# A change to a kernel

A Trainium2 kernel in Tile. Each change is traced through the code before it is run; then its result is given, and at the end why.

## The inputs

From the reference program:

~~~python
kernel_name = 'mk_cond_resid_d1_seqx_r2_c37050'
_drawn_inputs = setup_inputs
def setup_inputs(seed: int=0):
    np.random.seed(seed)
    _w = jnp.asarray
    def _rec_inputs():
        import jax
        import jax.numpy as jnp
        _rk = jax.random.key(seed)
        x = 7.22e-05 + 1 * jax.random.normal(jax.random.fold_in(_rk, 1), (8, 512, 1024), jnp.float32)
        _lenS = 512 - jax.random.randint(jax.random.fold_in(_rk, 7), (8,), 0, max(1, 512 // 4) + 1, jnp.int32)
        _lenS2 = 512 - jax.random.randint(jax.random.fold_in(_rk, 8), (8,), 0, max(1, 512 // 4) + 1, jnp.int32)
        cond_2048 = jax.random.bernoulli(jax.random.fold_in(_rk, 11), 0.5063, (8, 1024)).astype(jnp.float32)
        return (x, cond_2048)
    x, cond_2048 = _rec_inputs()
    def _L0_cond_setup():
        import jax, jax.numpy as jnp
        import numpy as np
        NH = 8
        NEG = -1e+30
        key = jax.random.key(seed)
        k1, k2, k3, k4 = jax.random.split(key, 4)
        B, D, T = (4, 512, 1024)
        x = jax.random.normal(k1, (B, D, T), dtype=jnp.float32)
        mask = jax.random.randint(k2, (B, T), 0, 2).astype(jnp.float32)
        lim = float(np.sqrt(6.0 / (D + D)))
        Wq = jax.random.uniform(k3, (D, D), dtype=jnp.float32, minval=-lim, maxval=lim)
        Wo = jax.random.uniform(k4, (D, D), dtype=jnp.float32, minval=-lim, maxval=lim)
        return {'x': x, 'mask': mask, 'Wq': Wq, 'Wo': Wo}
    _L0_cond_all = _L0_cond_setup()
    _L0_cond_in = {k: v for k, v in _L0_cond_all.items() if k in ('Wq', 'Wo')}
    del _L0_cond_all
    return {'x': x, 'cond_2048': cond_2048, 'L0_cond_Wq': _L0_cond_in['Wq'], 'L0_cond_Wo': _L0_cond_in['Wo']}
def setup_inputs(seed=0):
    import zlib
    import numpy as np
    out = dict(_drawn_inputs(seed))
    spreads = {}
    factors = {}
    for name, (base, spread) in spreads.items():
        noise = np.random.default_rng([zlib.crc32(name.encode()), seed]).standard_normal(out[name].shape)
        drawn = base * np.exp(spread * noise) if base else spread * noise
        out[name] = jnp.asarray(drawn.astype(out[name].dtype))
    for name, factor in factors.items():
        out[name] = (out[name] * factor).astype(out[name].dtype)
    return out
~~~

## The kernel

This version passes the check below. Parts that the changes do not touch are left out, as marked.

~~~python
import math
from collections import defaultdict, deque
from contextlib import ExitStack
import concourse.bass as bass
import concourse.tile as tile
from concourse import mybir
from concourse.masks import make_identity
from concourse._compat import with_exitstack
F32 = mybir.dt.float32
I32 = mybir.dt.int32
BF16 = mybir.dt.bfloat16
AF = mybir.ActivationFunctionType
ALU = mybir.AluOpType
AX = mybir.AxisListType
PSUM = bass.MemoryType.PSUM
DRAM = bass.MemoryType.DRAM
NH = 8
NEG = -1e30
BIG = 3.0e38
Q = 32
SHORT = 536
LONG = 576
TINY = 1e-26
@with_exitstack
def attention_of_all_tokens(ctx, tc, x, mask, out, ident, wqT, woT):
    nc = tc.nc
    B, D, T = x.shape
    P = 128
    DK = D // NH
    SCALE = 1.0 / math.sqrt(DK)
    ND = D // P
    NT = T // P
    NB = 512
    NN = T // NB
    G = NB // P
    A = P // Q
    sb = ctx.enter_context(tc.tile_pool(name="gsb", bufs=2))
    ps = ctx.enter_context(tc.tile_pool(name="gps", bufs=2, space=PSUM))
    dr = ctx.enter_context(tc.tile_pool(name="gdr", bufs=2, space=DRAM))
    def bank(name):
        return ps.tile([P, NB], F32, tag="t", name=name, bufs=4)
    xs, cqs, ncs, npens = {}, {}, {}, {}
    def load_batch(b):
        xs[b] = []
        for c in range(ND):
            xt = sb.tile([P, T], F32, tag="x", name=f"x_{b}_{c}", bufs=ND)
            nc.sync.dma_start(xt, x[b, c * P : (c + 1) * P, :])
            xs[b].append(xt)
    def load_mask(b):
        cq = sb.tile([P, NT], F32, tag="cq", name=f"cq_{b}")
        with nc.allow_non_contiguous_dma(reason="a column of the mask"):
            nc.sync.dma_start(cq, mask[b].rearrange("(t p) -> p t", p=P))
        n = sb.tile([P, NB], F32, tag="nc", name=f"nc_{b}")
# ... lines 54 to 59 left out
        npen = sb.tile([P, T], F32, tag="npen", name=f"npen_{b}")
# ... lines 61 to 64 left out
    def prep_tasks(b, pr):
        nm = f"{b}_{pr}"
        qT = sb.tile([P, T], F32, tag="qT", name=f"qT_{nm}", bufs=1)
        def project(n):
# ... lines 69 to 81 left out
            for h in range(2):
                rows = slice(h * DK, (h + 1) * DK)
                q2 = sb.tile([P, T], F32, tag="q2", name=f"q2_{nm}_{h}", bufs=3)
# ... lines 85 to 87 left out
                k2 = sb.tile([P, NB], F32, tag="k2", name=f"k2_{nm}_{h}", bufs=3)
                nc.gpsimd.tensor_tensor(k2, q2[:, 0:NB], ncs[b], ALU.mult)
                q2s[b, pr, h], k2s[b, pr, h] = q2, k2
        def values():
            v = sb.tile([P, T], F32, tag="v", name=f"v_{nm}", bufs=1)
            nc.vector.transpose(
                v.rearrange("p (j b) -> p b j", j=Q), qT.rearrange("p (b j) -> p b j", j=Q)
            )
            vds[b, pr] = dr.tile([P, T], F32, tag="vd", name=f"vd_{nm}", bufs=3)
            nc.sync.dma_start(vds[b, pr], v)
        return [lambda n=n: project(n) for n in range(NN)] + [values]
    vds = {}
    def spread(b, pr, h):
        if (b, pr) not in vds:
            return
        v4 = sb.tile([P, DK, T // Q], F32, tag="v4", name=f"v4_{b}_{pr}_{h}", bufs=2)
        for a in range(A):
            nc.sync.dma_start(
                v4[a * Q : (a + 1) * Q, :, :].rearrange("i (d j) b -> i d (j b)", d=2),
                vds[b, pr][h * DK : (h + 1) * DK, :].rearrange("(d i) n -> i d n", i=Q),
            )
        v4s[b, pr, h] = v4
    es, rs, sums, ris, tes, rbs, cTs, avs = {}, {}, {}, {}, {}, {}, {}, {}
    def scores(u):
# ... lines 112 to 114 left out
        s = ps.tile([P, T], F32, tag="s", name=f"s_{nm}")
# ... lines 116 to 124 left out
        if c == 0:
            sums[b, pr, h] = sb.tile([P, NT], F32, tag="sum", name=f"sum_{nm}")
            rs[b, pr, h] = sb.tile([P, T // Q, NT, Q], F32, tag="r", name=f"r_{nm}")
        e = sb.tile([P, T], F32, tag="e", name=f"e_{nm}", bufs=3)
        least = sb.tile([P, 1], F32, tag="least", name=f"least_{nm}", bufs=4)
# ... lines 130 to 136 left out
    def turn(u):
        b, pr, h, c = u
        nc.vector.transpose(
            rs[b, pr, h][:, :, c, :], es.pop(u).rearrange("p (b j) -> p b j", j=Q)
        )
    def invert(head):
        ris[head] = sb.tile([P, NT], F32, tag="ri", name="ri_%d_%d_%d" % head)
        nc.vector.reciprocal(ris[head], sums.pop(head))
    def shares(head):
# ... lines 146 to 148 left out
        pt = bank(f"pr_{nm}")
        nc.tensor.transpose(pt[:NT, :P], ri, ident)
        rt = sb.tile([NT, P], F32, tag="rt", name=f"rt_{nm}")
        nc.scalar.copy(rt, pt[:NT, :P])
        row = dr.tile([NT, P], F32, tag="row", name=f"row_{nm}")
        nc.sync.dma_start(row, rt)
        if h == 0:
            rbs[b, pr] = sb.tile([P, T], F32, tag="rb", name=f"rb_{nm}", bufs=1)
# ... lines 157 to 160 left out
    def attend(head, part):
# ... lines 162 to 166 left out
        av = avs[head]
# ... lines 168 to 180 left out
        rows = slice(h * DK, (h + 1) * DK)
        if h == 0:
            tes[b, pr] = [
                sb.tile([P, NT, A, Q], F32, tag=f"te{m}", name=f"te{m}_{nm}", bufs=1)
                for m in range(2)
            ]
            cTs[b, pr] = [
                sb.tile([P, NB], F32, tag="cT", name=f"cT_{nm}_{n}", bufs=10) for n in range(NN)
# ... lines 189 to 208 left out
    def output(b, ec, n):
        nm = f"{b}_{ec}_{n}"
        cols = slice(n * NB, (n + 1) * NB)
        xr = sb.tile([P, NB], F32, tag="xr", name=f"xr_{nm}")
# ... lines 213 to 222 left out
        o = sb.tile([P, NB], F32, tag="o", name=f"o_{nm}")
# ... lines 224 to 226 left out
    order = [(b, pr) for b in range(B) for pr in range(ND)]
    heads = [(b, pr, h) for b, pr in order for h in range(2)]
    preps, outs = deque(), deque()
    with tc.manual_schedule():
# ... lines 231 to 236 left out
        last = None
        for i in range(len(heads) + 1):
            head = heads[i] if i < len(heads) else None
            before = heads[i - 1] if i else None
            if head:
# ... lines 242 to 246 left out
                elif pr == ND - 2 and b + 1 < B:
                    load_batch(b + 1)
                    load_mask(b + 1)
            for s in range(NT // 2):
                for c in (2 * s, 2 * s + 1):
                    if head:
                        scores((*head, c))
                    if last:
                        turn(last)
                        if last[3] == NT - 1:
                            invert(last[:3])
                    last = (*head, c) if head else None
                if s in (1, 2) and before:
                    attend(before, s - 1)
                    if s == 2 and order.index(before[:2]) + 1 < len(order):
                        spread(*order[order.index(before[:2]) + 1], before[2])
                if s in (0, 3):
                    if preps:
# ... lines 265 to 271 left out
def attention_of_kept_tokens(ctx, tc, x, mask, wq, wo, out, ident, wqT, woT, verdict, flag):
    nc = tc.nc
    B, D, T = x.shape
    P = 128
    DK = D // NH
    SCALE = 1.0 / math.sqrt(DK)
    ND = D // P
    NT = T // P
    NB = 512
    NN = T // NB
    A = P // Q
    NQ = 4
    G16 = D // Q
    TQ = T // A
    KQ = TQ // Q
    XB = 4
    GB = 6
    OB = 4
    WARM = 5
    NC = -(-LONG // P)
    LAST = NC - 1
    LP = LAST * P
    W = NC * P
    WQ = LP + DK
    R = LP + Q
    assert LP < SHORT <= LP + Q and LONG == LP + DK and DK == P // 2
    NK = KH = END = 0
    sizes, places, slots = [], [], []
    heads = [slice(h * DK, (h + 1) * DK) for h in range(2)]
    def fit_to(n):
        nonlocal NK, KH, END
        NK, KH, END = n, n // 2, n - LP
        assert 0 < END <= Q
        sizes[:] = [P] * LAST + [Q]
        places[:] = [slice(Q + c * P, Q + (c + 1) * P) for c in range(LAST)] + [slice(0, Q)]
        slots[:] = [slice(c * P, (c + 1) * P) for c in range(LAST)] + [slice(NK - Q, NK)]
    sb = ctx.enter_context(tc.tile_pool(name="fsb", bufs=2))
    ps = ctx.enter_context(tc.tile_pool(name="fps", bufs=2, space=PSUM))
    dr = ctx.enter_context(tc.tile_pool(name="fdr", bufs=2, space=DRAM))
    keep = ctx.enter_context(tc.tile_pool(name="keep", bufs=1))
    within = keep.tile([P, Q], F32, name="within")
    key = keep.tile([P, NC], F32, name="key")
    kept = keep.tile([P, B], F32, name="kept")
    origin = keep.tile([P, NT], I32, name="origin")
    block_origin = keep.tile([P, B, KQ], I32, name="block_origin")
    pads = keep.tile([P, B, NC], F32, name="pads")
    pens = keep.tile([P, B, NC], F32, name="pens")
    blanks = keep.tile([P, B, NC], F32, name="blanks")
    low = keep.tile([P, 2, LAST], F32, name="low")
    lowest = keep.tile([P, Q], F32, name="lowest")
    sums = [keep.tile([P, 2, NC], F32, name=f"sums_{i}") for i in range(2)]
    ris = [keep.tile([P, Q], F32, name=f"ris_{i}") for i in range(2)]
    turned = keep.tile([B * A, KQ, B * A], F32, name="turned")
    tick = keep.tile([1, 1], F32, name="tick")
    mark_of = keep.tile([1, 1], F32, name="mark_of")
    seen = {}
    ranks = dr.tile([B * A, TQ], F32, name="ranks", bufs=1)
    first_ranks = dr.tile([A, TQ], F32, name="first_ranks", bufs=1)
    rows_of_x = [dr.tile([T + 1, D], F32, name=f"xd_{b}", bufs=1) for b in range(B)]
    def bank(name, tag="t"):
        return ps.tile([P, NB], F32, tag=tag, name=name, bufs=2)
    weights = {}
    xs, xbars, xins, xcs, searches = {}, {}, {}, {}, {}
    stores = [[], []]
    homes_of_x = [keep.tile([P, G16, TQ], F32, name=f"x_{i}") for i in range(XB)]
    for b in range(B):
        xs[b] = homes_of_x[b % XB]
    def by_quarter(t, a):
        return t.rearrange("(g f) (a n) -> a f g n", f=Q, a=A)[a]
    def load_half(b, r):
        cols = slice(r * TQ // 2, (r + 1) * TQ // 2)
        for a in range(A):
            nc.sync.dma_start(
                xs[b][a * Q : (a + 1) * Q, :, cols], by_quarter(x[b], a)[:, :, cols]
            )
    def turn(b, i):
        n = TQ // NQ
        xt = sb.tile([P, n // Q, D], F32, tag="xt", name=f"xt_{b}_{i}", bufs=2)
        nc.vector.transpose(
            xt.rearrange("p k (g f) -> p k g f", f=Q),
            xs[b][:, :, i * n : (i + 1) * n].rearrange("p g (k t) -> p k g t", t=Q),
        )
        def store():
            to = rows_of_x[b][:T, :].rearrange("(p k) c -> p k c", p=P)
            nc.sync.dma_start(to[:, i * n // Q : (i + 1) * n // Q, :], xt)
        stores[1].append(store)
    first = homes_of_x[XB - 1].rearrange("p (d r) n -> p d (r n)", d=ND)
    def load_first():
        for r in range(2):
            cols = slice(r * T // 2, (r + 1) * T // 2)
            for d in range(ND):
                nc.sync.dma_start(first[:, d, cols], x[0, d * P : (d + 1) * P, cols])
    def turn_first():
        for a in range(A):
            tag, bufs = ("e", 4) if a > 1 else ("xt", 2)
            xt = sb.tile([P, 2, D], F32, tag=tag, name=f"xt_0_{a}", bufs=bufs)
            for r in range(2):
                pt = bank(f"x_{a}_{r}", ("t", "av")[r])
                at = a * TQ + r * P
                for d in range(ND):
                    nc.tensor.transpose(
                        pt[:, d * P : (d + 1) * P], first[:, d, at : at + P], ident
                    )
                (nc.scalar.copy, nc.vector.tensor_copy)[r](xt[:, r, :], pt)
                nc.sync.dma_start(rows_of_x[0][at : at + P, :], xt[:, r, :])
    def add_first(d):
        if d == 0:
            xbars[0] = sb.tile([P, ND], F32, tag="xbar", name="xbar_0")
        nc.vector.tensor_reduce(xbars[0][:, d : d + 1], first[:, d, :], axis=AX.X, op=ALU.add)
    def end_rows(b):
        nc.gpsimd.dma_start(rows_of_x[b][T : T + 1, :], seen["zero"])
    def add_features(b, i):
        if i == 0:
            xbars[b] = sb.tile([P, G16], F32, tag="xbar", name=f"xbar_{b}")
        cols = slice(i * ND, (i + 1) * ND)
        nc.vector.tensor_reduce(xbars[b][:, cols], xs[b][:, cols, :], axis=AX.X, op=ALU.add)
    def place_ranks(b):
        rank = sb.tile([P, T], F32, tag="rank", name=f"rank_{b}", bufs=1)
        found = sb.tile([P, NC], F32, tag="found", name=f"found_{b}")
        if b:
            source = sb.tile([P, NC], I32, tag="source", name=f"source_{b}")
        else:
            source = keep.tile([P, NC], I32, name="source_0")
        searches[b] = rank, found, source
    def load_ranks(b, queue=None):
        place_ranks(b)
        of = ranks[b * A : (b + 1) * A, :] if b else first_ranks
        (queue or nc.sync).dma_start(
            searches[b][0], of.rearrange("a n -> (a n)").partition_broadcast(P)
        )
    def search(b, i, by_sign=False):
        rank, found, source = searches[b]
        junk = sb.tile([P, T], BF16, tag="junk", name=f"junk_{b}_{i}", bufs=1)
        col = slice(i, i + 1)
        n = T - i * P
        if by_sign:
# ... lines 408 to 423 left out
    def hold(at):
        if at:
            pair, c = at
            e = es[pair, c]
            nc.gpsimd.tensor_copy(tick, e[0:1, 0, 0, 0:1] if c < LAST else e[0:1, 0, 0:1])
    def gather(b, i, at=None):
# ... lines 430 to 433 left out
        xin = sb.tile([P, D], F32, tag="xin", name=f"xin_{b}_{i}", bufs=NC)
# ... lines 435 to 441 left out
    def place_tokens(b):
        if b not in xcs:
            xcs[b] = sb.tile([P, ND, NK + 1], F32, tag="xc", name=f"xc_{b}", bufs=2)
# ... lines 445 to 449 left out
        pt = bank(f"xc_{b}_{i}", tag)
# ... lines 451 to 460 left out
    def put_mean(b):
        place_tokens(b)
        if b == 0:
            nc.vector.tensor_scalar(xcs[b][:, :, NK], xbars[0], 1.0 / T, None, ALU.mult)
            return
        pm = bank(f"mean_{b}")
        for q in range(A):
            nc.tensor.matmul(
                pm[q * Q : (q + 1) * Q, :ND], within, xbars[b][:, q::A], start=True, stop=True
            )
        nc.vector.tensor_scalar(xcs[b][:, :, NK], pm[:, :ND], 1.0 / T, None, ALU.mult)
    qTs, qms, vs, tops, biases, shares = {}, {}, {}, {}, {}, {}
    def project(pair, hf, late=False):
        b, pr = pair
        nm = f"{b}_{pr}"
        if hf == 0:
            qTs[pair] = sb.tile([P, WQ], F32, tag="qT", name=f"qT_{nm}", bufs=2)
# ... lines 478 to 491 left out
    def copy_queries(pair, hf, pq):
        qT, nm = qTs[pair], "%d_%d" % pair
        note(nc.scalar.copy(qT[:, hf * KH : (hf + 1) * KH], pq[:, :KH]))
        if hf == 1:
            nc.scalar.copy(
                qT[:, NK:WQ], pq[:, KH - (WQ - NK) : KH]
            )
            qms[pair] = sb.tile([P, 1], F32, tag="qm", name=f"qm_{nm}", bufs=4)
            nc.vector.tensor_copy(qms[pair], pq[:, KH : KH + 1])
    pqs, ended = {}, {}
    def sweep(pair, k):
        b, pr = pair
        nm = f"{b}_{pr}"
        if k == 0:
            qTs[pair] = sb.tile([P, WQ], F32, tag="qT", name=f"qT_{nm}", bufs=2)
            pqs[pair] = [bank(f"pq_{nm}_{hf}") for hf in range(2)]
        for d in range(ND):
            for r in range(2):
# ... lines 510 to 512 left out
                for h in range(2):
# ... lines 514 to 521 left out
                    if k == 1 and ended:
                        tc.add_manual_dep(mm.ins, ended.pop("by"), behind, reason="other row tiles' banks")
        if k:
            finish_queries(pair, pqs.pop(pair))
    def finish_queries(pair, pq):
        qT = qTs[pair]
        for hf in range(2):
            note(nc.scalar.copy(qT[:, hf * KH : (hf + 1) * KH], pq[hf][:, :KH]))
        nc.scalar.copy(
            qT[:, NK:WQ], pq[1][:, KH - (WQ - NK) : KH]
        )
        qms[pair] = sb.tile([P, 1], F32, tag="qm", name="qm_%d_%d" % pair, bufs=4)
        nc.vector.tensor_copy(qms[pair], pq[1][:, KH : KH + 1])
    def turn_values(pair, by=None):
        nm = "%d_%d" % pair
        qT = qTs[pair]
        v = vs[pair] = sb.tile([P, NC, P], F32, tag="v", name=f"v_{nm}", bufs=2)
# ... lines 539 to 553 left out
    def square(pair):
        sq = sb.tile([P, NC, P], F32, tag="sq", name="sq_%d_%d" % pair, bufs=1)
        nc.scalar.activation(sq, vs[pair], AF.Square)
        return sq
    def top_of(pair, sq):
        nm = "%d_%d" % pair
        lengths = sb.tile([P, 2 * NC], F32, tag="len", name=f"len_{nm}")
        nc.vector.tensor_reduce(
            lengths,
            sq.rearrange("p c (h d) -> p (c h) d", h=2),
            axis=AX.X,
            op=ALU.add,
        )
        tops[pair] = sb.tile([P, 1], F32, tag="top", name=f"top_{nm}")
        nc.vector.tensor_reduce(tops[pair], lengths, axis=AX.X, op=ALU.max)
    def bias_of(pair, first=False):
# ... lines 570 to 573 left out
        else:
            pt = ps.tile([P, 2, NB], F32, tag="s", name=f"top_{nm}")
        top = tops.pop(pair)
        m = sb.tile([P, 1], F32, tag="m", name=f"m_{nm}")
# ... lines 578 to 592 left out
        biases[pair] = sb.tile([P, NC], F32, tag="bias", name=f"bias_{nm}")
        nc.vector.tensor_scalar(biases[pair], pens[:, b, :], m, None, ALU.add)
    def blank_share(pair):
        b, pr = pair
        nm = f"{b}_{pr}"
        share = sb.tile([P, NC], F32, tag="share", name=f"share_{nm}")
        nc.scalar.activation(share, biases[pair], AF.Exp)
        nc.vector.tensor_tensor(share, share, blanks[:, b, :], ALU.mult)
        nc.vector.tensor_tensor(share, pads[:, b, :], share, ALU.subtract)
        shares[pair] = share
# ... lines 603 to 605 left out
    def note(read):
        reader[0] = reader[0] or read.ins.name
    raw, latest = {}, {}
    def products(pair, c):
        qT, nm = qTs[pair], "%d_%d_%d" % (*pair, c)
        if c < LAST:
            s = [ps.tile([P, 2, NB], F32, tag="s", name=f"s_{nm}_{h}") for h in range(2)]
# ... lines 613 to 625 left out
        else:
            s = ps.tile([P, 2, NB], F32, tag="s", name=f"s_{nm}")
# ... lines 628 to 638 left out
    def scores(pair, c):
        if (pair, c) not in raw:
            products(pair, c)
        of = raw.pop((pair, c))
        nm = "%d_%d_%d" % (*pair, c)
        acc = sums[pair[1] % 2]
        if c < LAST:
            e = sb.tile([P, 2, 2, KH], F32, tag="e", name=f"e_{nm}", bufs=4)
        else:
            e = sb.tile([P, 2, KH], F32, tag="el", name=f"el_{nm}")
# ... lines 649 to 660 left out
    def weigh(pair, c, cross):
# ... lines 662 to 666 left out
        for r in range(2):
            rows = slice(r * DK, (r + 1) * DK)
            hf = r ^ cross
            for h in range(2):
# ... lines 671 to 677 left out
                if reader[1]:
                    tc.add_manual_dep(mm.ins, reader[1], behind, reason="other row tiles' banks")
                    reader[1] = None
    def weigh_behind(pair, before, c):
        cross = c in (2, 4)
        if c == 0 and not before:
            return
        reader[1], reader[0] = reader[0] or (c != 1 and pair and latest["by"]), None
        if c == 0:
            weigh(before, LAST - 1, cross)
            weigh(before, LAST, cross)
            return
        if c > 1:
            weigh(pair, c - 2, cross)
        weigh(pair, c - 1, cross)
    def place_contexts(pair):
        cTs[pair] = sb.tile([P, NK], F32, tag="cT", name="cT_%d_%d" % pair, bufs=2 * ND - 1)
        return cTs[pair]
    def end_values(pair):
        cT = place_contexts(pair)
        for hf, av in enumerate(avs.pop(pair)):
            read = nc.scalar.copy(cT[:, hf * KH : (hf + 1) * KH], av[:, :KH])
        ended["by"] = read.ins.name
    def end_values_last(pair):
        cT = place_contexts(pair)
        for hf, av in enumerate(avs.pop(pair)):
            cols = slice(hf * KH, (hf + 1) * KH)
            nc.vector.tensor_tensor(cT[:, cols], av[:, :KH], plain[pair][:, cols], ALU.mult)
        nc.vector.tensor_copy(cT[:, NK - 1 : NK], qms.pop(pair))
    def spread(pair, inv):
        rb = sb.tile([P, W], F32, tag="rb", name="rb_%d_%d" % pair)
        rbs[pair] = rb.rearrange("p (c a j) -> p a c j", a=A, j=Q)
        plain[pair] = rb
        for at, n in ((0, LAST), (LAST, 1)):
# ... lines 712 to 722 left out
    def inverses(pair):
        b, pr = pair
        acc, ri = sums[pr % 2], ris[pr % 2]
        nc.vector.tensor_tensor(
            acc, acc, shares.pop(pair).unsqueeze(1).to_broadcast([P, 2, NC]), ALU.add
        )
        inv = ri[:, : 2 * NC].rearrange("p (h c) -> p h c", h=2)
        nc.vector.tensor_scalar(inv[:, :, :LAST], acc[:, :, :LAST], TINY, None, ALU.max)
        nc.vector.reciprocal(inv[:, :, :LAST], inv[:, :, :LAST])
        nc.vector.tensor_copy(inv[:, :, LAST], acc[:, :, LAST])
        return inv
    def keep_lowest(pair):
        acc = sums[pair[1] % 2]
        nc.vector.tensor_tensor(low, low, acc[:, :, :LAST], ALU.min)
    def invert(pair):
# ... lines 738 to 740 left out
        rt = sb.tile([P, Q], F32, tag="rt", name=f"rt_{b}_{pr}")
        nc.vector.transpose(rt, ri)
        keep_lowest(pair)
        row = dr.tile([P, Q], F32, tag="row", name=f"row_{b}_{pr}")
        nc.sync.dma_start(row, rt)
        rb = sb.tile([P, A, NC * Q], F32, tag="rb", name=f"rb_{b}_{pr}")
        for h in range(2):
            part = row.rearrange("(a q) j -> a (q j)", a=A)[:, h * NC * Q : (h + 1) * NC * Q]
            nc.sync.dma_start(rb[h * DK : (h + 1) * DK], part.partition_broadcast(DK))
        rbs[pair] = rb.rearrange("p a (c j) -> p a c j", j=Q)
    def sum_last(pair):
        rb = rbs[pair]
        end = rb[:, 0, LAST, :]
        nc.vector.tensor_tensor(end, end, rb[:, A // 2, LAST, :], ALU.add)
        nc.vector.tensor_tensor(lowest, lowest, end, ALU.min)
        nc.vector.tensor_scalar(end, end, TINY, None, ALU.max)
        nc.vector.reciprocal(end, end)
    def contexts(pair):
        sum_last(pair)
        cT, rb = cTs[pair], rbs.pop(pair)
        full = cT[:, :LP].rearrange("p (c a j) -> p a c j", a=A, j=Q)
        nc.vector.tensor_tensor(full, full, rb[:, :, :LAST, :], ALU.mult)
        nc.vector.tensor_tensor(cT[:, LP:], cT[:, LP:], rb[:, 0, LAST, :END], ALU.mult)
        nc.vector.tensor_copy(cT[:, NK - 1 : NK], qms.pop(pair))
    ods, gs = {}, {}
    def place_outputs(b):
        if b not in ods:
            ods[b] = dr.tile([R, D], F32, tag="od", name=f"od_{b}")
        return ods[b]
    def output(b, i, ahead=False):
        n = sizes[i]
        parts = P // n
        w = D // parts
        po = bank(f"po_{b}_{i}")
        for pr in range(ND):
            for j in range(parts):
                nc.tensor.matmul(
                    po[j * n : (j + 1) * n, :w],
# ... lines 779 to 784 left out
        oc = sb.tile([P, D], F32, tag="oc", name=f"oc_{b}_{i}", bufs=OB)
        made = nc.scalar.copy(oc[:, :w], po[:, :w])
        if not ahead:
            note(made)
        nc.gpsimd.dma_start(od[places[i], :].rearrange("n (j w) -> j n w", j=parts), oc[:, :w])
    partials = {}
    def begin_output(b, i, tag="t"):
        n = sizes[i]
        parts = P // n
        w = D // parts
        if tag == "t":
            po = bank(f"pa_{b}_{i}")
        else:
            po = ps.tile([P, 2, NB], F32, tag=tag, name=f"pa_{b}_{i}")[:, 0, :]
        for pr in range(ND - 1):
            for j in range(parts):
                nc.tensor.matmul(
                    po[j * n : (j + 1) * n, :w],
                    cTs[b, pr][:, slots[i]],
                    woT[:, pr, j * w : (j + 1) * w],
                    start=(pr == 0),
                    stop=(pr == ND - 2),
                )
        pa = sb.tile([P, D], F32, tag="xin", name=f"pa_{b}_{i}", bufs=NC)
        note(nc.scalar.copy(pa[:, :w], po[:, :w]))
        partials[i] = pa
    def end_output(b, i, tag):
        n = sizes[i]
        parts = P // n
        w = D // parts
        od = place_outputs(b)
        po = bank(f"po_{b}_{i}", tag)
        for j in range(parts):
            nc.tensor.matmul(
                po[j * n : (j + 1) * n, :w],
                cTs[b, ND - 1][:, slots[i]],
                woT[:, ND - 1, j * w : (j + 1) * w],
                start=True,
                stop=True,
            )
        oc = sb.tile([P, D], F32, tag="oc", name=f"oc_{b}_{i}", bufs=OB)
        nc.vector.tensor_tensor(oc[:, :w], po[:, :w], partials[i][:, :w], ALU.add)
        nc.sync.dma_start(od[places[i], :].rearrange("n (j w) -> j n w", j=parts), oc[:, :w])
    def place_blocks():
        for a in range(A):
            nc.vector.tensor_copy(
                block_origin[a * Q : (a + 1) * Q, :, :],
                turned.rearrange("t k (b a) -> t b k a", a=A)[:, :, :, a],
            )
        by_chunk = turned[:, :, (B - 1) * A : B * A].rearrange("t (h k) a -> t k a h", h=2)
        for k in range(A):
            nc.vector.tensor_copy(
                origin[k * Q : (k + 1) * Q, :].rearrange("t (a h) -> t a h", h=2),
                by_chunk[:, k, :, :],
            )
    def fetch(b, i, at):
        hold(at)
        g = sb.tile([P, D], F32, tag="g", name=f"g_{b}_{i}", bufs=GB)
        nc.gpsimd.indirect_dma_start(
            out=g,
            out_offset=None,
            in_=ods[b],
            in_offset=bass.IndirectOffsetOnAxis(ap=block_origin[:, b, i : i + 1], axis=0),
        )
        gs[b, i] = g
    def finish_block(b, i):
        whole = sb.tile([P, G16, Q], F32, tag="whole", name=f"whole_{b}_{i}", bufs=2)
        nc.vector.transpose(whole, gs.pop((b, i)).rearrange("p (g f) -> p g f", f=Q))
        part = xs[b][:, :, i * Q : (i + 1) * Q]
        nc.gpsimd.tensor_tensor(part, whole, part, ALU.add)
        n = KQ // 2
        if (i + 1) % n == 0:
            cols = slice((i + 1 - n) * Q, (i + 1) * Q)
            def store():
                for a in range(A):
                    nc.sync.dma_start(
                        by_quarter(out[b], a)[:, :, cols], xs[b][a * Q : (a + 1) * Q, :, cols]
                    )
            stores[0].append(store)
    def load_last():
        xs[B] = homes_of_x[B % XB].rearrange("p (d r) n -> p d (r n)", d=ND)
        for d in range(ND):
            nc.sync.dma_start(xs[B][:, d, :], x[B - 1, d * P : (d + 1) * P, :])
    def fetch_last(b, of):
        for i in of:
            tag, bufs = ("xin", NC) if i < NT - GB else ("g", GB)
            g = sb.tile([P, D], F32, tag=tag, name=f"g_{b}_{i}", bufs=bufs)
            rows = min(R, Q + (i // 2 + 1) * TQ)
            nc.gpsimd.indirect_dma_start(
                out=g,
                out_offset=None,
                in_=ods[b][:rows, :],
                in_offset=bass.IndirectOffsetOnAxis(ap=origin[:, i : i + 1], axis=0),
            )
            gs[b, i] = g
    def finish_tokens(b, i):
        xr = xs[B][:, :, i * P : (i + 1) * P]
        pt = bank(f"o_{b}_{i}", ("t", "av")[i % 2])
        for d in range(ND):
            cols = slice(d * P, (d + 1) * P)
            nc.tensor.transpose(pt[:, cols], gs[b, i][:, cols], ident)
        nc.vector.tensor_tensor(xr, pt.rearrange("p (d t) -> p d t", d=ND), xr, ALU.add)
        if i in (3, 5, 7):
            cols = slice((0 if i == 3 else i - 1) * P, (i + 1) * P)
            nc.sync.dma_start(
                out[b, :, cols].rearrange("(d p) t -> p d t", p=P), xs[B][:, :, cols]
            )
    def issue_stores():
        for store in stores[1]:
            store()
        stores[1] = stores[0]
        stores[0] = []
    pairs = [(b, pr) for b in range(B) for pr in range(ND)]
    def place_row(nm, e):
        weights[nm, e] = sb.tile([P, D], F32, tag="g", name=f"{nm}_{e}", bufs=GB)
    def load_row(w, nm, e):
        if (nm, e) not in weights:
            place_row(nm, e)
        nc.sync.dma_start(weights[nm, e], w[e * P : (e + 1) * P, :])
    def load_wo():
        for e in range(ND):
            load_row(wo, "wo", e)
    def turn_weights(wT, nm, d):
        pt = bank(f"{nm}_t{d}")
        for e in range(ND):
            nc.tensor.transpose(
                pt[:, e * P : (e + 1) * P], weights[nm, e][:, d * P : (d + 1) * P], ident
            )
        note(nc.scalar.copy(wT[:, d, :], pt))
    def turn_row(wT, nm, e):
        pt = bank(f"{nm}_r{e}")
        for d in range(ND):
            cols = slice(d * P, (d + 1) * P)
            nc.tensor.transpose(pt[:, cols], weights[nm, e][:, cols], ident)
        note(nc.scalar.copy(wT[:, :, e * P : (e + 1) * P], pt.rearrange("p (d f) -> p d f", d=ND)))
    def early():
        BA = B * A
        mrow = keep.tile([BA, TQ], F32, name="mrow")
        nc.sync.dma_start(mrow, mask.rearrange("b (a n) -> (b a) n", a=A))
        load_first()
        make_identity(nc, ident)
        ones = keep.tile([BA, P], F32, name="ones")
        nc.gpsimd.memset(ones, 1.0)
        upto = sb.tile([P, 3, TQ], F32, tag="e", name="upto", bufs=4)
        order = upto[:, 2, :]
        plainly = sb.tile([P, 2, TQ], F32, tag="g", name="plainly", bufs=GB)
        at = keep.tile([P, 2], F32, name="at")
        at_first = keep.tile([P, 2], F32, name="at_first")
        fold = keep.tile([P, 1], F32, name="fold")
        before = keep.tile([BA, B, A], F32, name="before")
        same = keep.tile([BA, B], F32, name="same")
        def count(t, pattern, mult):
            nc.gpsimd.iota(
                t,
                pattern=pattern,
                base=0,
                channel_multiplier=mult,
                allow_small_or_imprecise_dtypes=True,
            )
        def where(t, src, pattern, op, base, mult):
            nc.gpsimd.affine_select(
                t, src, pattern=pattern, compare_op=op, fill=0.0, base=base, channel_multiplier=mult
            )
        count(order, [[1, TQ]], 0)
        count(at_first, [[P, 2]], 1)
        count(at, [[A, 2]], KQ)
        for k in range(A):
            nc.gpsimd.memset(fold[k * Q : (k + 1) * Q, :], float(k * (1 - KQ * Q)))
        where(same, ones[:, :B], [[-A, B]], ALU.is_ge, 0, 1)
        where(same, same, [[A, B]], ALU.is_ge, A - 1, -1)
        nc.gpsimd.tensor_copy(before, same.unsqueeze(2).to_broadcast([BA, B, A]))
        where(before, before, [[A, B], [1, A]], ALU.is_gt, 0, -1)
        count(key, [[P, NC]], 1)
        for ri in ris:
            nc.gpsimd.memset(ri, 1.0)
        for h in range(2):
            nc.vector.tensor_scalar(
                plainly[:, h, :], order, at_first[:, h : h + 1], None, ALU.is_ge
            )
        totals = keep.tile([BA, 2], F32, name="totals")
        spread = sb.tile([BA, 3, TQ], F32, tag="e", name="spread", bufs=4)
        odd = spread[:, 2, :]
        nc.vector.tensor_reduce(totals[:, 0:1], mrow, axis=AX.X, op=ALU.add)
        nc.vector.tensor_tensor(odd, mrow, mrow, ALU.mult)
        nc.vector.tensor_tensor(odd, odd, mrow, ALU.not_equal)
        nc.vector.tensor_reduce(totals[:, 1:2], odd, axis=AX.X, op=ALU.add)
        nc.vector.tensor_copy(spread[:, 0:2, :], totals.unsqueeze(2).to_broadcast([BA, 2, TQ]))
        nc.vector.tensor_scalar(at, at, fold, None, ALU.add)
        for h in range(2):
            nc.vector.tensor_scalar(upto[:, h, :], order, at[:, h : h + 1], None, ALU.is_ge)
        pt = bank("mcol_t")
# ... lines 976 to 979 left out
        mcol = keep.tile([P, 2 * BA], F32, name="mcol")
# ... lines 981 to 1000 left out
        first_rank = keep.tile([A, TQ], F32, name="first_rank_row")
# ... lines 1002 to 1008 left out
        most = keep.tile([P, 2], F32, name="most")
        nc.vector.tensor_scalar(most[:, 1:2], pk[:, B : B + 1], float(T), None, ALU.mult)
        nc.vector.tensor_scalar(key[DK:P, LAST:NC], key[DK:P, LAST:NC], float(-DK), None, ALU.add)
        seen["between"] = keep.tile([P, NC], F32, name="between")
        nc.vector.tensor_scalar(seen["between"], key, 0.5, None, ALU.add)
        nc.vector.tensor_reduce(most[:, 0:1], kept, axis=AX.X, op=ALU.max)
        nc.vector.tensor_tensor(most[:, 0:1], most[:, 0:1], most[:, 1:2], ALU.add)
        nc.vector.tensor_scalar(verdict, most[:, 0:1], float(2 * T), None, ALU.min)
        nc.vector.tensor_reduce(
            within, ident.rearrange("p (a f) -> p f a", a=A), axis=AX.X, op=ALU.add
        )
        seen["zero"] = sb.tile([1, D], F32, tag="oc", name="zero", bufs=OB)
        nc.gpsimd.memset(seen["zero"], 0.0)
        end_rows(0)
        turn_first()
        pr = rank_rows("rank_t", BA, upto)
        rank = keep.tile([BA, TQ], F32, name="rank_row")
        nc.scalar.copy(rank, pr[:BA, :TQ])
        nc.scalar.copy(
            rank[:A, :].rearrange("p (t k) -> p k t", k=KQ),
            first_rank.rearrange("p (k t) -> p k t", k=KQ),
        )
        nc.gpsimd.dma_start(ranks, rank)
        seen["mrow"], seen["rank"] = mrow, rank
        for e in range(2):
            load_row(wq, "wq", e)
# ... lines 1035 to 1037 left out
        for b in range(B):
            nc.vector.tensor_scalar(pads[:, b, :], key, kept[:, b : b + 1], None, ALU.is_ge)
        nc.vector.tensor_scalar(pens, pads, NEG, None, ALU.mult)
        for i in range(NC):
            if i < ND:
                add_first(i)
            search(0, i, True)
        warm(WARM)
        turn_row(wqT, "wq", 0)
    def mark(nm, copy=None):
        pt = bank(f"mark_{nm}")
        nc.tensor.matmul(
            pt[heads[0], 0:1], ident[heads[0], heads[0]], ident[heads[0], 0:1], start=True, stop=True
        )
        note((copy or nc.vector.tensor_copy)(mark_of, pt[0:1, 0:1]))
    def warm(n, w=4):
        pt = bank("warm")[:, : w * P].rearrange("p (d f) -> p d f", d=w)
        for i in range(n):
            nc.tensor.matmul(
                pt, ident, ident.unsqueeze(1).to_broadcast([P, w, P]), start=True, stop=True
            )
    def count_blanks():
        for c in range(LAST):
            nc.vector.tensor_scalar(blanks[:, :, c], kept, -1.0, float(NK), ALU.mult, ALU.add)
        nc.vector.tensor_scalar(
            blanks[:DK, :, LAST], kept[:DK, :], -1.0, float(KH), ALU.mult, ALU.add
        )
        nc.vector.tensor_scalar(blanks[:DK, :, LAST], blanks[:DK, :, LAST], 0.0, None, ALU.max)
        nc.vector.tensor_scalar(
            blanks[DK:P, :, LAST], kept[DK:P, :], -1.0, float(NK), ALU.mult, ALU.add
        )
        nc.vector.tensor_scalar(
            blanks[DK:P, :, LAST], blanks[DK:P, :, LAST], float(KH), None, ALU.min
        )
    def place_all():
        mrow, rank = seen["mrow"], seen["rank"]
        homes = sb.tile([B * A, 2, TQ], F32, tag="oc", name="homes", bufs=OB)
        home, wrap = homes[:, 0, :], homes[:, 1, :]
        seen["home"] = home
        nc.vector.tensor_scalar(home, rank, float(-NK), None, ALU.add)
        nc.vector.tensor_tensor(
            home.rearrange("p (t k) -> p t k", k=KQ),
            home.rearrange("p (t k) -> p t k", k=KQ),
            mrow.rearrange("p (k t) -> p t k", k=KQ),
            ALU.mult,
        )
        nc.vector.tensor_scalar(home, home, float(NK - 1 + Q), None, ALU.add)
        nc.vector.tensor_scalar(wrap, home, float(R), float(-NK), ALU.is_ge, ALU.mult)
        nc.vector.tensor_tensor(home, home, wrap, ALU.add)
    def turn_places():
        nc.vector.transpose(turned, seen["home"].rearrange("p (t k) -> p k t", k=KQ))
    def plan():
        todo = defaultdict(list)
        held = {}
        def put(b, pr, c, task, *args, rank=0):
            todo[b, pr, c].append((rank, task, args))
        def squares(pair):
            held[pair] = square(pair)
        for p, (b, pr) in enumerate(pairs[:-1]):
            ahead = pairs[p + 1]
            if p:
                put(b, pr, 1, sweep, ahead, 1, rank=5)
            put(b, pr, 2, turn_values, ahead, rank=5)
            early = pr in (1, 2) or not b and pr < 3
            put(b, pr, 2 if early else 3, squares, ahead, rank=7.9 if early else 5)
            put(b, pr, 3, lambda pair: top_of(pair, held.pop(pair)), ahead, rank=0 if early else 7.9)
            put(b, pr, 4, bias_of, ahead, rank=-1 if 0 < b < B - 1 else 6.4)
            put(b, pr, 4, blank_share, ahead, rank=6.5)
        for n in range(1, B):
            b = n - 2
            if n == 1:
# ... lines 1109 to 1113 left out
                turned = [(0, 2, 2), (0, 2, 2), (0, 2, 3), (0, 2, 4), (0, 2, 4)]
            else:
                put(b, 1, 3, load_ranks, n)
                put(b, 2, 0, load_half, n, 0)
# ... lines 1118 to 1127 left out
            def rank_in(slot):
                return 4 if slot[2] == 1 else 8
            for i in range(NQ):
                put(*turns[i], turn, n, i, rank=rank_in(turns[i]))
                put(*feats[i], add_features, n, i, rank=rank_in(feats[i]))
            for i in range(NC):
                put(*finds[i], search, n, i, rank=rank_in(finds[i]))
                put(*takes[i], gather, n, i, (takes[i][:2], takes[i][2]), rank=2)
                by = nc.scalar.copy if turned[i] == (0, 2, 3) else None
                put(*turned[i], collect, n, i, "t", by, rank=5.5 if i in (0, 2) else 6.5)
            put(*mean, put_mean, n, rank=5.5)
        for b in range(B - 1):
            nxt = b + 1
            if b < B - 2:
# ... lines 1142 to 1150 left out
                ends = [(nxt + 1, *at) for at in ends]
            else:
                put(nxt, 0, 4, output, b, 0, rank=6)
                put(nxt, 1, 2, output, b, LAST, rank=6)
                put(nxt, 1, 3, output, b, 1, rank=6)
                put(nxt, 1, 4, output, b, 2, rank=6)
                put(nxt, 1, 4, output, b, 3, rank=6.2)
                slots = [(2, 0), (2, 1), (2, 2), (2, 2), (2, 3), (2, 3), (2, 4), (2, 4)]
                ends = [(2, 3), (2, 4), (2, 4), (3, 1), (3, 1), (3, 1), (3, 2), (3, 2)]
                slots = [(nxt, *at) for at in slots]
                ends = [(nxt, *at) for at in ends]
            for i in range(NT):
                put(*slots[i], fetch, b, i, (slots[i][:2], slots[i][2]), rank=3)
            for i, at in enumerate(ends):
                put(*at, finish_block, b, i, rank=8)
        last = B - 1
        put(last, 1, 3, load_last)
        for i, j in enumerate((0, 1, LAST)):
            put(last, 3, 2 + i, begin_output, last, j, rank=7)
        for d in range(ND):
            put(0, 3, 3 + d // 2, turn_weights, woT, "wo", d, rank=7)
        for at in ((0, 0), (0, 1), (last, 0)):
            put(*at, 3, mark, "%d_%d" % at, nc.scalar.copy if at == (0, 1) else None, rank=6)
        put(0, 2, 1, load_wo)
        for r in range(2):
            put(1, r, 1, load_half, 0, r, rank=8)
        for e in (2, 3):
            put(0, 0, e - 1, turn_row, wqT, "wq", e, rank=4)
        put(0, 1, 0, place_all, rank=8)
        put(0, 1, 0, turn_places, rank=8.1)
        put(0, 2, 0, place_blocks, rank=8)
        return todo
    def late(n):
# ... lines 1184 to 1192 left out
        for e in range(2, ND):
            place_row("wq", e)
        nc.gpsimd.tensor_copy(weights["wq", 2][:, 0:1], xins[0][LAST - 1][:, 0:1])
        for e in range(2, ND):
            load_row(wq, "wq", e)
# ... lines 1198 to 1200 left out
        copies = (nc.scalar.copy, nc.vector.tensor_copy)
        warm(3)
        for i in range(NC):
            collect(0, i, ("t", "av")[i % 2], copies[i % 2])
            if i < 2:
                warm(1, 2)
            if i * P + sizes[i] >= KH > i * P:
                project(pairs[0], 0)
        put_mean(0)
# ... lines 1210 to 1221 left out
        inv = None
        for p, pair in enumerate(pairs):
            b, pr = pair
            before = pairs[p - 1] if p else None
            final = p + 1 == len(pairs)
            for c in range(NC):
                scores(pair, c)
                if c == 0 and before and not final:
                    sweep(pairs[p + 1], 0)
                tasks = sorted(todo[b, pr, c], key=lambda t: t[0])
                for rank, task, args in tasks:
                    if rank < 0:
                        task(*args)
                weigh_behind(pair, before, c)
                if c == 0 and before:
                    end_values(before)
                    if final:
                        inv = inverses(before)
                    else:
                        invert(before)
                for rank, task, args in tasks:
# ... lines 1243 to 1258 left out
                issue_stores()
        last = pairs[-1]
        weigh_behind(None, last, 0)
        inv = inverses(last)
        spread(last, inv)
        begin_output(B - 1, LAST - 1, "s")
        issue_stores()
        issue_stores()
        sum_last(last)
        end_values_last(last)
        for j, i in enumerate((LAST, 0, 1)):
            end_output(B - 1, i, ("t", "av")[j % 2])
        fetch_last(B - 1, range(2))
        begin_output(B - 1, LAST - 2, "s")
        for j, i in enumerate((LAST - 1, LAST - 2)):
            end_output(B - 1, i, ("av", "t")[j])
        fetch_last(B - 1, range(2, NT))
        warm(2)
        keep_lowest(last)
        worst = sb.tile([P, 2], F32, tag="worst", name="worst")
        nc.vector.tensor_reduce(
            worst[:, 0:1], low.rearrange("p h c -> p (h c)"), axis=AX.X, op=ALU.min
        )
        nc.vector.tensor_reduce(worst[:, 1:2], lowest, axis=AX.X, op=ALU.min)
        nc.vector.tensor_tensor(worst[:, 0:1], worst[:, 0:1], worst[:, 1:2], ALU.min)
        pt = bank("worst_t")
        nc.tensor.transpose(pt[:1, :P], worst[:, 0:1], ident)
        one = sb.tile([1, 1], F32, tag="one", name="one")
        nc.vector.tensor_reduce(one, pt[:1, :P], axis=AX.X, op=ALU.min)
        nc.vector.tensor_scalar(one, one, TINY, None, ALU.is_lt)
        nc.vector.tensor_copy(flag, one)
        for i in range(NT):
            finish_tokens(B - 1, i)
            if i < NT - 1:
                warm(1, 2)
    return early, late
@with_exitstack
def turn_all_weights(ctx, tc, weights, ident):
    nc = tc.nc
    P, ND, D = weights[0][1].shape
    sb = ctx.enter_context(tc.tile_pool(name="wsb", bufs=2 * ND))
    ps = ctx.enter_context(tc.tile_pool(name="wps", bufs=2, space=PSUM))
    for k, (w, wT) in enumerate(weights):
        rows = []
        for e in range(ND):
            t = sb.tile([P, D], F32, tag="w", name=f"w_{k}_{e}")
            nc.sync.dma_start(t, w[e * P : (e + 1) * P, :])
            rows.append(t)
        for d in range(ND):
            pt = ps.tile([P, D], F32, tag="wt", name=f"wt_{k}_{d}")
            for e in range(ND):
                nc.tensor.transpose(
                    pt[:, e * P : (e + 1) * P], rows[e][:, d * P : (d + 1) * P], ident
                )
            nc.scalar.copy(wT[:, d, :], pt)
# ... lines 1314 to 1322 left out
):
    nc = tc.nc
    B, D, T = x.shape
    P = 128
    ND = D // P
    const = ctx.enter_context(tc.tile_pool(name="const", bufs=1))
    ident = const.tile([P, P], F32, name="ident")
    wqT = const.tile([P, ND, D], F32, name="wqT")
    woT = const.tile([P, ND, D], F32, name="woT")
    verdict = const.tile([P, 1], I32, name="verdict")
    flag = const.tile([1, 1], I32, name="flag")
# ... lines 1334 to 1347 left out
_INS = ['x', 'cond_2048', 'L0_cond_Wq', 'L0_cond_Wo']
_OUTS = [((8, 512, 1024), 'float32')]
def kernel(**inputs):
# ... lines 1351 to 1357 left out
    for name in _INS:
        a = _np.ascontiguousarray(inputs[name])
        arrays[f"in_{name}_dram"] = a
        args.append(nc.dram_tensor(f"in_{name}_dram", a.shape, _mybir.dt.from_np(a.dtype), kind="ExternalInput").ap())
    for i, (shape, dtype) in enumerate(_OUTS):
        dt = _mybir.dt.from_np(_np.dtype(dtype))
        args.append(nc.dram_tensor(f"out_{i}_dram", shape, dt, kind="ExternalOutput").ap())
# ... lines 1365 to 1370 left out
~~~

## The check

Each version is built for the chip and then run in the instruction-level simulator with its race detector on. The run must end, and the outputs must be finite and agree with the reference within bounds. A version can fail by a data race, a semaphore race, a deadlock, NaN or inf, wrong values, a read of memory that it has not written, or a refusal by the build. The simulator fills memory that was never written with NaN and refuses most reads of bytes that still belong to an earlier tile. Tile gives a tile its slot at its first write; tiles of one tag take their slots in the order in which the code first writes them, while other ready work may be reordered; a deadlock over slots is found when the kernel is built.

## Change 1, to the kernel above

~~~diff
--- before.py
+++ after.py
@@ -326,6 +326,7 @@
     mark_of = keep.tile([1, 1], F32, name="mark_of")
     seen = {}
     ranks = dr.tile([B * A, TQ], F32, name="ranks", bufs=1)
+    last_homes = dr.tile([1, TQ], F32, name="last_homes", bufs=1)
     first_ranks = dr.tile([A, TQ], F32, name="first_ranks", bufs=1)
     rows_of_x = [dr.tile([T + 1, D], F32, name=f"xd_{b}", bufs=1) for b in range(B)]
     def bank(name, tag="t"):
@@ -822,9 +823,54 @@
                 start=True,
                 stop=True,
             )
-        oc = sb.tile([P, D], F32, tag="oc", name=f"oc_{b}_{i}", bufs=OB)
+        tag, bufs = ("whole", 2) if i in (LAST, LAST - 2) else ("oc", OB)
+        oc = sb.tile([P, D], F32, tag=tag, name=f"oc_{b}_{i}", bufs=bufs)
         nc.vector.tensor_tensor(oc[:, :w], po[:, :w], partials[i][:, :w], ALU.add)
         nc.sync.dma_start(od[places[i], :].rearrange("n (j w) -> j n w", j=parts), oc[:, :w])
+        ocs[i] = oc
+    ocs, chosen = {}, {}
+    def load_homes():
+        seen["homes"] = sb.tile([P, TQ], F32, tag="rank", name="last_homes", bufs=1)
+        nc.sync.dma_start(
+            seen["homes"], last_homes.rearrange("a n -> (a n)").partition_broadcast(P)
+        )
+    def choose(i):
+        free = homes_of_x[(B - 1) % XB].rearrange("p g n -> p (g n)")
+        chosen[i] = free[:, i * TQ : (i + 1) * TQ]
+        n = sizes[i]
+        for a in range(P // n):
+            rows = slice(a * n, (a + 1) * n)
+            nc.vector.tensor_scalar(
+                chosen[i][rows, :].rearrange("p (k t) -> p k t", k=KQ),
+                seen["homes"][rows, :].rearrange("p (t k) -> p k t", k=KQ),
+                key[rows, i % LAST : i % LAST + 1],
+                float(-a * n if i == LAST else Q),
+                ALU.subtract,
+                ALU.is_equal,
+            )
+    def deal_quarter(b, ds):
+        xr = xs[B][:, ds, T - TQ :]
+        pt = bank(f"dealt_{ds.start}", ("t", "av")[ds.start % 4 // 2])
+        order = (LAST, 0, 1, LAST - 1, LAST - 2)
+        for d in range(ds.start, ds.stop):
+            at = pt[:, (d - ds.start) * TQ : (d - ds.start + 1) * TQ]
+            for i in order:
+                n = sizes[i]
+                rows = slice(d * n, (d + 1) * n) if i == LAST else slice(0, P)
+                cols = slice(0, P) if i == LAST else slice(d * P, (d + 1) * P)
+                nc.tensor.matmul(
+                    at,
+                    ocs[i][rows, cols],
+                    chosen[i][rows, :],
+                    start=(i == order[0]),
+                    stop=(i == order[-1]),
+                )
+        nc.vector.tensor_tensor(xr, pt.rearrange("p (d t) -> p d t", t=TQ), xr, ALU.add)
+    def store_quarter(b, a):
+        cols = slice(a * TQ, (a + 1) * TQ)
+        nc.sync.dma_start(
+            out[b, :, cols].rearrange("(d p) t -> p d t", p=P), xs[B][:, :, cols]
+        )
     def place_blocks():
         for a in range(A):
             nc.vector.tensor_copy(
@@ -884,11 +930,8 @@
             cols = slice(d * P, (d + 1) * P)
             nc.tensor.transpose(pt[:, cols], gs[b, i][:, cols], ident)
         nc.vector.tensor_tensor(xr, pt.rearrange("p (d t) -> p d t", d=ND), xr, ALU.add)
-        if i in (3, 5, 7):
-            cols = slice((0 if i == 3 else i - 1) * P, (i + 1) * P)
-            nc.sync.dma_start(
-                out[b, :, cols].rearrange("(d p) t -> p d t", p=P), xs[B][:, :, cols]
-            )
+        if i % 2:
+            store_quarter(b, i // 2)
     def issue_stores():
         for store in stores[1]:
             store()
@@ -1086,6 +1129,7 @@
         nc.vector.tensor_tensor(home, home, wrap, ALU.add)
     def turn_places():
         nc.vector.transpose(turned, seen["home"].rearrange("p (t k) -> p k t", k=KQ))
+        nc.sync.dma_start(last_homes, seen["home"][B * A - 1 : B * A, :])
     def plan():
         todo = defaultdict(list)
         held = {}
@@ -1165,6 +1209,9 @@
                 put(*at, finish_block, b, i, rank=8)
         last = B - 1
         put(last, 1, 3, load_last)
+        put(last, 1, 0, load_homes)
+        for i, at in enumerate(((2, 3), (2, 4), (3, 0), (3, 1), (3, 2))):
+            put(last, *at, choose, i, rank=9)
         for i, j in enumerate((0, 1, LAST)):
             put(last, 3, 2 + i, begin_output, last, j, rank=7)
         for d in range(ND):
@@ -1272,8 +1319,8 @@
         begin_output(B - 1, LAST - 2, "s")
         for j, i in enumerate((LAST - 1, LAST - 2)):
             end_output(B - 1, i, ("av", "t")[j])
-        fetch_last(B - 1, range(2, NT))
-        warm(2)
+        fetch_last(B - 1, range(2, NT - 2))
+        deal_quarter(B - 1, slice(0, 2))
         keep_lowest(last)
         worst = sb.tile([P, 2], F32, tag="worst", name="worst")
         nc.vector.tensor_reduce(
@@ -1287,10 +1334,10 @@
         nc.vector.tensor_reduce(one, pt[:1, :P], axis=AX.X, op=ALU.min)
         nc.vector.tensor_scalar(one, one, TINY, None, ALU.is_lt)
         nc.vector.tensor_copy(flag, one)
-        for i in range(NT):
+        deal_quarter(B - 1, slice(2, ND))
+        store_quarter(B - 1, A - 1)
+        for i in range(NT - 2):
             finish_tokens(B - 1, i)
-            if i < NT - 1:
-                warm(1, 2)
     return early, late
 @with_exitstack
 def turn_all_weights(ctx, tc, weights, ident):
~~~

### Trace

1. The diff, in order.
 - `last_homes`: a new DRAM tile of [1, 256], one buffer.
 - `end_output`: `oc` of chunks LAST and LAST-2 moves to tag "whole" (2 slots), the other three stay in "oc" (4 slots), and all are kept in `ocs`.
 - `load_homes`: an SBUF tile in tag "rank" (1 slot), broadcast from `last_homes`.
 - `choose(i)`: five one-hot blocks written into `homes_of_x[3]`.
 - `deal_quarter`: fp32 matmuls into a "t" or "av" bank, added into `xs[B]`.
 - `store_quarter` replaces the stores of `finish_tokens`.
 - `turn_places`: one more DMA, SBUF row 31 to DRAM.
 - `plan`: the new tasks. Tail: `fetch_last` stops at 6, `finish_tokens` runs 0..5, three `warm` calls go.

2. Constants. NC=5, LAST=4, LP=512, R=544, TQ=256, KQ=8, A=4, ND=4, XB=4. `sizes` = [128,128,128,128,32]. `places[c]` = rows 32+128c onward, and `places[LAST]` = rows 0..31. NK lies in 513..544 by `assert 0 < END <= Q`; 536 serves below, since the call of `fit_to` is not printed.

3. Is the right row of `home` saved? `mask.rearrange("b (a n) -> (b a) n")` makes row 31 batch 7, quarter 3, that is tokens 768..1023. The DMA takes `seen["home"][31:32, :]`, [1,256] into [1,256], after `place_all` (rank 8) made it. `homes` stays in its "oc" slot until this DMA ends, because Tile releases a tile behind all its accessors.

4. Order of elements. `home` viewed as "(t k)" is multiplied by `mrow` viewed as "(k t)", so element t*8+k belongs to token k*32+t. `choose` writes "(k t)" from "(t k)": output k*32+t takes input t*8+k. First trip 0→0; token 33 (k=1, t=1) reads 9; token 255 (k=7, t=31) reads 255. These agree.

5. Is the one-hot right? `key[p,c]` = 128c+p, changed only at `key[DK:P, LAST:NC]`. For i=2 the test is home − (256+p) == 32, that is home = 288+p, which is `places[2]` row p. For i=LAST, `i % LAST` picks column 0; rows 32a+q test home − (32a+q) == −32a, so home = q. A token not kept has home 567, at least 544, minus 536 = 31: slot NK−1, the mean column written by `qms`. A kept token has 31+rank; the 513th has 544−536 = 8, slot 504+8 = 512. Every home meets exactly one chunk, so nothing is counted twice. All values are integers below 2^24 and exact in fp32.

6. Does `ocs[LAST]` hold what is read? `end_output` puts part j at rows 32j, columns 0..127, holding features 128j onward. The deal reads rows 32d, columns 0:128, against `chosen[LAST]` rows 32d, whose copy of the selection is in the same rows. Shapes: lhsT [32,128], rhs [32,256], out [128,256]. For the others lhsT is [128,128] and rhs [128,256]. Both operands are in SBUF with equal start partitions (0, 32, 64, 96), positions that the Trainium skill on TensorE lists.

7. Could a zero weight meet NaN? Every row of `oc` enters the sum. Pad tokens come from the zero row `end_rows` writes, sums are floored at TINY before the reciprocal, and all 128 rows of each `oc` are written at the columns read. The score lines are partly left out; the printed lines show finite pads.

8. Accumulation in one bank. "dealt_0" holds d=0 in columns 0..255 and d=1 in 256..511. Each group sets `start` at LAST and ends at LAST-2. The Trainium skill on PSUM says that a `first_mm` clears bits over the whole bank, not data. Would d=1's start cut d=0's group? The loop finishes all five matmuls of d=0 before d=1 opens, and same-bank TensorE instructions keep queue order, so d=0's data stays and is not added to again.

9. Row tiles. LAST uses a 32-row tile at 32d, its neighbours the full 128 rows, in one bank. The TensorE page says overlap arises where row groups differ. The 32-row tiles of d=0 and d=1 are disjoint, but four full-array matmuls stand between them, sharing every row group with both, and matmuls start and complete in program order. How the simulator judges a 32-row tile beside a full one is not shown; the kernel's manual dependencies named "other row tiles' banks" show that it does look at this subject. No pair of disjoint row tiles is adjacent, yet some doubt stays.

10. Who owns `homes_of_x[3]` when `choose` writes? It serves `first`, `xs[3]` and `xs[7]`. `xs[7]` is read by `turn(7,·)` and `add_features(7,·)`, planned around batch 5 or 6 (their slots are left out) and needed before `sweep` of (7,0). `finish_block` runs only for b below 7. `choose` starts at (7,2,3), and being the same tile, write-after-read edges exist. 5×256 = 1280 of 4096 columns. No overlap with `xs[8]`, which is home 0.

11. Tag "rank": rank_7 is loaded at (5,1,3) and searched before its gathers; `last_homes` comes at (7,1,0), before the first `choose`, and nothing takes the slot later. The shared name of the DRAM and SBUF tile has a parallel: `pa_{b}_{i}` names both a bank and an SBUF tile.

12. Tags "whole" and "oc". Both are 2 KiB, no growth. The last `finish_block` sits at (7,3,2), before any `end_output`; LAST and LAST-2 then take the two slots and hold them. "oc" takes chunks 0, 1 and LAST-1, three of four. No later tile asks for either tag, so no cycle.

13. PSUM order: end_output uses t, av, t, av, t; then dealt_0 on t, worst_t on t, dealt_2 on av (2%4//2 = 1), then `finish_tokens` alternating. Each bank is read by one vector op before reuse is needed. `warm` fed nothing, so no wait is lost.

14. Coverage. `finish_tokens` 0..5 covers tokens 0..767, storing quarters 0, 1, 2 at i=1, 3, 5; the deals cover 768..1023 for d=0..3, and quarter 3 is stored after both. `fetch_last` uses four "g" slots of six. `xr` is [128,2,256], matching the bank view, with one PSUM input.

15. Task dispatch for rank 9 is in left-out lines; ranks 8 and 8.1 are already used there, and nothing printed drops higher ones.

16. Weighing: indices, slots, order and coverage close. The riskiest access is the mixed 32-row and 128-row accumulation in one bank, closed by loop order and TensorE's in-order matmuls. The forecast is a pass.

Verdict before the run: it passes the check (chance of passing: 77 in 100).

### Result

The version failed with a data race.

~~~text
PsumBankConflict: PSUM bank conflict (core 0): PE WRITE(dealt_0_8731) and the earlier PE WRITE(dealt_0_8731) both use PSUM bank 1, partitions 0-31, and nothing orders them: the earlier instruction is PE instruction #4597 and engine PE is only synchronized with PE instructions through #4596. PSUM collision: two Tensor Engine matmuls from different row tiles (stationary operands at SBUF partitions 0 and 32, tiling mode 32x128) write the same PSUM bank quadrant (partitions 0-127 and 0-127) without ordering. The PE array runs different row tiles of one tiling mode concurrently; on trn2 this is NRT error 1004 (PSUM_COLLISION) at 4 or more fp32 columns per matmul and silently wrong sums at 1-2 columns.
Prior Instruction I-8732 :  PE Matmult wait:S[DVE_49]>=1036 out=[dt.float32@dealt_0_8731_set:[[512, 128], [1, 256]]] in=[dt.float32@x_3_105_set+1024:[[4096, 32], [1, 256]], dt.float32@oc_7_4_8678_set:[[512, 32], [1, 128]]] start_tensor_calc=True stop_tensor_calc=False tile_size=(32, 128) tile_position=(0, 0) 
Current Instruction I-8737 :  PE Matmult out=[dt.float32@dealt_0_8731_set+256:[[512, 128], [1, 256]]] in=[dt.float32@x_3_105_set+132096:[[4096, 32], [1, 256]], dt.float32@oc_7_4_8678_set+16384:[[512, 32], [1, 128]]] start_tensor_calc=True stop_tensor_calc=False tile_size=(32, 128) tile_position=(32, 0) 
~~~

## Trying a fix

The message names two writes to `dealt_0`: prior I-8732, on rows 0-31 of `oc_7_4` at tile position (0, 0), and current I-8737, on rows 32-63 at position (32, 0), output offset 256. `deal_quarter` puts d=0 and d=1 in one `bank`. For `i == LAST` its line `rows = slice(d * n, (d + 1) * n)` selects row tile 32d. Five matmuls make up each d, so d=1's first is the fifth after d=0's first. Step 9 relied on the full-array matmuls between them, but queue order is not accepted between row tiles of one mode, and PE is synchronized only through #4596, not #4597. `deal_quarter(B - 1, slice(2, ND))` repeats the slip with rows 64 and 96. A repair must keep different row tiles out of one live bank. One PSUM tile per d does so for both calls, without new one-hot blocks.

~~~diff
--- before.py
+++ after.py
@@ -850,9 +850,7 @@
             )
     def deal_quarter(b, ds):
-        xr = xs[B][:, ds, T - TQ :]
-        pt = bank(f"dealt_{ds.start}", ("t", "av")[ds.start % 4 // 2])
         order = (LAST, 0, 1, LAST - 1, LAST - 2)
         for d in range(ds.start, ds.stop):
-            at = pt[:, (d - ds.start) * TQ : (d - ds.start + 1) * TQ]
+            at = bank(f"dealt_{d}", ("t", "av")[d % 2])[:, :TQ]
             for i in order:
                 n = sizes[i]
@@ -866,5 +864,6 @@
                     stop=(i == order[-1]),
                 )
-        nc.vector.tensor_tensor(xr, pt.rearrange("p (d t) -> p d t", t=TQ), xr, ALU.add)
+            xr = xs[B][:, d, T - TQ :]
+            nc.vector.tensor_tensor(xr, at, xr, ALU.add)
     def store_quarter(b, a):
         cols = slice(a * TQ, (a + 1) * TQ)
~~~

Each bank now receives one 32-row tile and four full-array matmuls, a mix that I-8732 through I-8736 already ran without a report. Reuse of a slot waits for the vector add that read it, which itself follows all five matmuls. The tags alternate within the existing two slots each, so PSUM does not grow. The remaining risk is a hidden fault in the later deals, the quarter stores or the numerical result; it is smaller than the fault cured. Chance of passing: 86 in 100.

The patched version passed the check.

The pass confirms that one PSUM tile per `d` removes the reported collision, and both calls of `deal_quarter` are mended. It cures the fault: the 32-row tiles of different `d` no longer share a live bank, and bank reuse waits for a vector read. The sentence that a repair must keep different row tiles out of one live bank is too strict: they may share one if the later tile's first matmul waits for the earlier tile's matmul to complete. Given up are the packing of two feature chunks in one bank and the single add over both. The pass does not test the mixed 32-row and 128-row accumulation on a chip, where the patched version was not run.

## Why change 1 failed

The deciding rule is in the Trainium skill on PSUM: different row tiles may not access one PSUM bank at the same time, and software has to keep them apart. Before the change, the last quarter was gathered and transposed with operands 128 rows high, so its matmuls brought no different row tiles together in one bank.

Whether a chip would be harmed by the failing version is unclear: matmuls start and complete in program order, and four full-array matmuls stand between the two row tiles.

The trace in hindsight. Step 9 went wrong. It found the exact place and both row tiles, then closed it with "four full-array matmuls stand between them" and "No pair of disjoint row tiles is adjacent". It took program order between matmuls for the ordering that the check asks for. The rule leaves that synchronization to software.

The printed code already showed the care needed: `sweep` and `weigh` add manual dependencies for "other row tiles' banks", while `deal_quarter` has none.

Step 8's "same-bank TensorE instructions keep queue order" is true, but across row tiles of one tiling mode the check does not accept queue order alone. Its `first_mm` reasoning is sound. Step 1 miscounts, without effect on the verdict: the diff removes two `warm` calls from the code, `warm(2)` and the `warm(1, 2)` in the last loop, not three. Step 16 dropped step 9's remaining doubt and called the access closed.

To carry over. When a change lets matmuls whose operands have fewer than 128 rows, at different start partitions, write one PSUM bank, even in disjoint columns, list the row tiles per bank. Then, for row tiles of one tiling mode in the same bank quadrant, give each its own PSUM tile, for example, or add a wait or an explicit drain between them. Intervening full-array matmuls in queue order did not count as ordering for this check.
